# A change to a kernel

A Trainium2 kernel in raw Bass. Each change is traced through the code before it is run; then its result is given, and at the end why.

## The inputs

From the reference program:

~~~python
kernel_name = 'mk_adj_resnorm_d2_adj_64_ac3c1c'
~~~

The reference program's inputs, by name, type and shape:

~~~text
x: float32 [4096, 64]
adj: float32 [4096, 4096]
L0_gnn_W1: float32 [64, 64]
L0_gnn_wih1: float32 [192, 64]
L0_gnn_whh1: float32 [192, 64]
L0_gnn_bih1: float32 [192]
L0_gnn_bhh1: float32 [192]
L0_gnn_W2: float32 [64, 64]
L0_gnn_wih2: float32 [192, 64]
L0_gnn_whh2: float32 [192, 64]
L0_gnn_bih2: float32 [192]
L0_gnn_bhh2: float32 [192]
L1_gnn_weight: float32 [64, 64]
L1_gnn_bias: float32 [64]
~~~

## The kernel

This version passes the check below. Parts that the changes do not touch are left out, as marked.

~~~python
from contextlib import ExitStack
import concourse.bass as bass
from concourse import mybir
F32 = mybir.dt.float32
BF16 = mybir.dt.bfloat16
F16 = mybir.dt.float16
U8 = mybir.dt.uint8
U16 = mybir.dt.uint16
I32 = mybir.dt.int32
U32 = mybir.dt.uint32
ALU = mybir.AluOpType
ACT = mybir.ActivationFunctionType
AX_X = mybir.AxisListType.X
P = 128
N = 4096
D = 64
CW = 512
NCH = N // CW
KT = CW // P
NT = N // P
NP = NT // 2
PW = 2 * CW
SLOTS = 7
NEIGH = 100
GUARD = NT // 2
EDGE_BIT = 7
CODE_ZERO = (1 << EDGE_BIT) + GUARD
CODE_SHIFT = 27
EXP_ONE = 1 << 23
EPS = 1e-5
ROOT = 0.125
SET_POOL = 14
HW = CW // 2
BLK = KT * CW
TRI = (0, 0, 2, 3, 4, 4, 4, 5)
KEPT = range(2, 6)
BY_TURNS = [0, 8, 1, 9, 2, 10, 3, 11, 4, 12, 5, 13, 6, 14, 7, 15]
PAIRS = [list(range(NP)), list(range(NP)),
# ... lines 39 to 42 left out
QUADS = [(slice(0, 2), slice(2, 4), slice(4, 6), slice(6, 8))] * 2 + \
    [(slice(0, 4, 2), slice(4, 6), slice(1, 4, 2), slice(6, 8))] + \
    [(slice(0, 2), slice(4, 6), slice(2, 4), slice(6, 8))] * 4 + \
    [(slice(0, 2), slice(5, 7), slice(2, 4), slice(4, 8, 3))]
NEED = [(8, 12, 16)] * 2 + [(8, 15, 16)] * 5 + [(8, 13, 16)]
TURN = [(0, 10), (0, 11), (0, 12), (0, 13), (1, 8), (1, 9), (1, 10), (1, 11), (1, 12),
        (0, 14), (0, 15)]
LOADS = [(b, q) for b in range(NCH) for q in PAIRS[b]] + [(NCH + s, q) for s, q in TURN] + [(NCH + 1, q) for q in (13, 14, 15)] + \
        [(NCH + s, q) for s in range(2, NCH) for q in range(2 * TRI[NCH - 1 - s], NP)]
LOAD_AT = {pair: n for n, pair in enumerate(LOADS)}
USED = [1 + max(n for n, (g, q) in enumerate(LOADS) if g == step) for step in range(2 * NCH)]
COMBINE = (0, 0, 0, 0, 0, 0, 0, 0)
GATES, SIG, TT, TANH, NEWH, RELU, NODE, TO_MID = 2, 2, 4, 5, 5, 6, 8, 9
FOLD, TO_BF, COUNT, START = 1, 3, 5, 6
KEEP, KEEP_ADD = 9, 10
EARLY = NCH - 2
CHAIN_EARLY = {6: {12: 1, 14: 1}, 7: {9: 1, 12: 1}}
N_EARLY = sum(sum(n.values()) for n in CHAIN_EARLY.values())
ALONG_PAIRS = {1: 12, 2: 12, 3: 12, 4: 12, 5: 12, 6: 13}
FIRST = [NCH * NP, *(NCH * NP + len(TURN) + sum(ALONG_PAIRS[u] for u in range(1, t))
                     for t in range(1, NCH))]
STATE_AT = [FIRST[1] - 1, *(n + SLOTS for n in FIRST[1:NCH - 1]), len(LOADS)]
RES_AT = [FIRST[1], *(n + SLOTS + 3 for n in FIRST[1:NCH - 1]), len(LOADS)]
ALONG = 4
ORDER = [(t - 2, i) for t in range(2, 7) for i in range(ALONG)] + \
# ... lines 68 to 71 left out
GATES_END, NODES_END = [(0, 4), (0, 5)], [(3, 4), (3, 5)]
AT = {block: n for n, block in enumerate(ORDER)}
RING = 5 * ALONG
NODE_AT = {1: 5, 2: 3, 3: 3, 4: 3, 5: 3, 6: 3}
SHARE_AT = {2: (0, 1, 4, 6), 3: (0, 1, 4, 6), 4: (0, 1, 4, 6), 5: (0, 1, 4, 6), 6: (0, 1, 4, 6)}
AHEAD = [(0, 4), (1, 4), (0, 5), (2, 4), (1, 5), (3, 4), (2, 5), (4, 4), (3, 5)]
REST = [block for block in ORDER[RING:] if block not in AHEAD]
PLACES = ["w0", "w1"] + [f"s{i}" for i in range(SLOTS)] + ["m"] + [f"d{i}" for i in range(1, 10)]
AGAIN = ["w0", "w1", "m"] + [f"d{i}" for i in range(1, 10)]
PLACE = {block: ("w0", "w1", "x" if n < 3 * ALONG else "k")[n % 3]
         for n, block in enumerate(ORDER[:RING])}
PLACE.update({block: f"d{n}" for n, block in zip((1, 3, 2, 5, 4, 7, 6, 9, 8), AHEAD)})
PLACE.update({block: (PLACES + AGAIN + AGAIN)[n] for n, block in enumerate(REST)})
BY_DVE = [REST[n] for n in (4, 6, 8, 10, 12, 14, 15, 17, 18, 20, 22, 24, 26, 28, 30, 32, 34)]
BY_ACT = [(0, 0), (0, 1), (0, 2), (0, 3), (1, 0), (1, 1), (1, 2), AHEAD[0]] + \
# ... lines 87 to 90 left out
ACT_EXPANDS = {1: (0, 0, 3), 2: (1, 1, 3), 3: (1, 1, 4), 4: (1, 1, 4), 5: (1, 1, 4),
               6: (1, 1, 3), 7: (1, 1, 2), 8: (1, 1, 3)}
DVE_EXPANDS = {1: (0, 0, 0), 2: (0, 0, 0), 3: (0, 0, 0), 4: (0, 0, 0), 5: (0, 0, 0), 6: (0, 0, 0),
               7: (0, 0, 3), 8: (2, 1, 4)}
ACT_END = (1, 1, 1, 1, 1, 1, 1, 0)
DVE_END = (1, 1, 1, 1, 1, 1, 1, 0)
def place_free(block):
    place = PLACE[block]
    before = [n for n in range(AT[block]) if PLACE[ORDER[n]] == place]
    if place[0] == "d":
        before.append(AT[int(place[1:]) // 2, 1 if int(place[1:]) % 2 else 3])
    return max(before) + 1 if before else 0
PLACE_USED = {f"s{i}": 1 + max(n for n in range(len(LOADS)) if n % SLOTS == i)
# ... lines 104 to 106 left out
AT_BI, AT_BH, AT_BNI, AT_BNH = AT_WT + D, AT_WT + D + 4, AT_WT + D + 8, AT_WT + D + 10
CONSTS = AT_BNH + 2
OUT_ACT = (0, 2, 4)
def tile_step(j, k):
    return 4 * j + 3 - k + (j > 3)
def chain_tiles(first, last):
    return [(n // KT, KT - 1 - n % KT) for n in range(first, last)]
def codes_count(j, k, late=True):
    n = KT * j + KT - 1 - k
    return n + 1 + (N_EARLY if late else 0)
CHAIN = [chain_tiles(*x) for x in ((0, 4), (4, 8), (8, 12), (12, 16), (16, 20), (20, 25), (25, 30),
                                   (30, 32), (32, 32))]
def build(nc, adj_t, x_t, x_pairs, w1, consts, bias, out):
    with ExitStack() as ctx:
        def sb(name, shape, dt):
            return ctx.enter_context(nc.sbuf_tensor(name, shape, dt))
        def sem(name):
            return ctx.enter_context(nc.semaphore(name))
# ... lines 125 to 134 left out
        run = [sb(f"run{i}", [P, N], U8) for i in range(2)]
        s_bf = sb("s_bf", [P, CW], BF16)
        mx = sb("mx", [P, CW], F32)
        m_high = sb("m_high", [P, CW], F32)
        kept = sb("kept", [P, len(KEPT) // 2, CW], F32)
        t_n = sb("t_n", [P, HW], F32)
        rz = sb("rz", [P, CW], F32)
        r_g, z_g = rz[:, 0:HW], rz[:, HW:CW]
        zh = r_g
        n_g = sb("n_g", [P, HW], F32)
        x_res = sb("x_res", [P, HW], F32)
        h_c = sb("h_c", [P, HW], F32)
        sq = sb("sq", [P, KT, D], F32)
        x1s = sb("x1s", [P, KT, 2, D], F32)
        x1, sup_f = x1s[:, :, 0, :], x1s[:, :, 1, :]
        stat = sb("stat", [P, NCH, KT], F32)
        var = sb("var", [P, NCH, KT], F32)
        rstd = sb("rstd", [P, NCH, KT], F32)
        mhalf = sb("mhalf", [P, KT], F32)
        sup_0 = sb("sup_0", [P, 2, KT, 2, D], F16)
        const = sb("const", [P, CONSTS], F32)
        w_rz = [const[:, AT_RZ + i * P:AT_RZ + (i + 1) * P] for i in range(2)]
        w_n = [const[:, AT_N + i * P:AT_N + (i + 1) * P] for i in range(2)]
        w_2 = const[:, AT_W2:AT_W2 + P]
        w_t = const[:, AT_WT:AT_WT + D]
        b_i, b_h = const[:, AT_BI:AT_BI + 4], const[:, AT_BH:AT_BH + 4]
        b_ni, b_nh = const[:, AT_BNI:AT_BNI + 2], const[:, AT_BNH:AT_BNH + 2]
        w_1 = sb("w_1", [P, P], F32)
        b_rz = sb("b_rz", [P, 4], F32)
        ones_f = kept[0:D, 0, 0:P]
        w_max = sb("w_max", [P, 4], F32)
        unscale = sb("unscale", [P, 1], F32)
        w_s, centre_s = kept[0:D, 1, 0:D], kept[:, 1, D:2 * D]
        bias_b = sb("bias_b", [P, KT, D], F32)
        ident2 = sb("ident2", [P, D], F32)
        to_x1s = sb("to_x1s", [P, 2 * P], F32)
        centre = sb("centre", [P, D], F32)
        tri = sb("tri", [P, P], BF16)
        code_bias = sb("code_bias", [P, 1], F32)
        start_bias = sb("start_bias", [P, 1], F32)
        m_acc = [ctx.enter_context(nc.psum_tensor(f"m_acc{i}", [P, CW], F32)) for i in range(2)]
        rz_ps, n_ps = [ctx.enter_context(nc.psum_tensor(name, [P, CW], F32))
                       for name in ("rz_ps", "n_ps")]
        node_ps = rz_ps
        out_ps = [ctx.enter_context(nc.psum_tensor(f"out{i}", [P, CW], F32)) for i in range(4)]
        count_ps, spare_ps = out_ps[0:2], out_ps[3]
        end_ps = out_ps + [m_acc[0], m_acc[1], n_ps, rz_ps]
        def m2_bank(b):
            return out_ps[2 + b % 2]
        def acc_bank(g):
            return m2_bank(2 * NCH - 1 - g) if g in (NCH, NCH + 1) else m_acc[g % 2]
        def kept_part(b):
            half = slice((b % 2) * D, (b % 2 + 1) * D)
            other = slice((1 - b % 2) * D, (2 - b % 2) * D)
            return half, other, (b - KEPT[0]) // 2
        def state_of(g):
            return hx[:, bass.ts(g if g < NCH else 2 * NCH - 1 - g, HW)]
        def block(j, i):
            at = ((NCH - 1 - j) * NCH + NCH - 1 - i) * BLK
            return codes[:, at:at + BLK]
        def dead(n):
            at = ((NCH - 1 - n // 2) * NCH + ALONG + 2 * (n % 2)) * BLK
            return codes[:, at:at + 2 * BLK]
        def weights(j, i):
            place = PLACE[j, i]
            n = int(place[1:] or 0)
            if place[0] == "w":
                return wexp[:, n, :]
            if place[0] == "s":
                return stream[:, n, :].bitcast(BF16)
            if place[0] == "d":
                return dead(n).bitcast(BF16)
            if place == "x":
                return s_in[:, NT * D // 2:].bitcast(BF16)
            if place == "k":
                return kept[:, :, :].rearrange("p a i -> p (a i)").bitcast(BF16)
            return s_mid[:, N // 4:N // 2].bitcast(BF16)
        def support(j):
            if j < 2:
                return sup_0[:, j]
            if j < 6:
                at = dead(0).bitcast(F16)[:, (j - 2) * CW:(j - 1) * CW]
            else:
                at = s_mid[:, 0:CW].bitcast(F16)[:, (j - 6) * CW:(j - 5) * CW]
            return at.rearrange("p (k h d) -> p k h d", h=2, d=D)
        def edges(c, b, first, n):
            at = (c * NCH + b) * BLK + first * CW
            return codes[:, at:at + n * CW]
        def quads(b, which):
            return codes[:, :].bitcast(U16).rearrange(
                "p (c b e) -> p c b e", c=NCH, b=NCH)[:, which, b, :]
        def tile_edges(c, k, dt):
            at = c * NCH * BLK
            return codes[:, at:at + NCH * BLK].bitcast(dt).rearrange(
                "p (b k i) -> p b k i", b=NCH, k=KT)[:, :, k, :]
        def running(n, dt):
            return run[n % 2][:, :].bitcast(dt).rearrange("p (b i) -> p b i", b=NCH)
        def halves(ps):
            return ps[:, :].rearrange("p (k h d) -> p k h d", h=2, d=D)
        def x1b_nodes(i):
            return x1b[:, i * KT * D:(i + 1) * KT * D].rearrange("p (k d) -> p k d", d=D)
        x_in = [sem(f"x_in{i}") for i in range(NCH)]
        w1_in, consts_loaded = sem("w1_in"), sem("consts_loaded")
        adj_in = [sem(f"adj_in{i}") for i in range(SLOTS)]
        pair_used, mask_made, sum_made = sem("pair_used"), sem("mask_made"), sem("sum_made")
        s_bf_made, count_done, start_made = sem("s_bf_made"), sem("count_done"), sem("start_made")
        guarded, run_made, codes_made = sem("guarded"), sem("run_made"), sem("codes_made")
        xw_done, xw_copied = sem("xw_done"), sem("xw_copied")
        high_copied, m_ready = sem("high_copied"), sem("m_ready")
        m2_copied, m2_kept = sem("m2_copied"), sem("m2_kept")
        state_in, rz_done, gates_done = sem("state_in"), sem("rz_done"), sem("gates_done")
        rz_made = sem("rz_made")
        t_made, n_made, d_made, h_made = sem("t_made"), sem("n_made"), sem("d_made"), sem("h_made")
        node_done, s_mid_made = sem("node_done"), sem("s_mid_made")
        x_c_in, sq_made, sums_of_sq = sem("x_c_in"), sem("sq_made"), sem("sums_of_sq")
        var_made, rstd_made, x1_made = sem("var_made"), sem("rstd_made"), sem("x1_made")
        bias_centred, x1b_made = sem("bias_centred"), sem("x1b_made")
        sup_high, sup_made = sem("sup_high"), sem("sup_made")
        by_act, by_dve, block_done = sem("by_act"), sem("by_dve"), sem("block_done")
        half_made, y_made = sem("half_made"), sem("y_made")
        o_by_act, o_by_dve = sem("o_by_act"), sem("o_by_dve")
        out_stored = sem("out_stored")
        set_pool, set_dve, scale_made = sem("set_pool"), sem("set_dve"), sem("scale_made")
        w_max_made, bound_done = sem("w_max_made"), sem("bound_done")
        w_s_done, w_s_made, to_sup_done = sem("w_s_done"), sem("w_s_made"), sem("to_sup_done")
        to_sup_made = sem("to_sup_made")
        blk = ctx.enter_context(nc.Block())
        @blk.sync
        def _(sp):
            def load_x(c):
                at = slice(c * HW, (c + 1) * HW)
                sp.dma_start(hx[:, at], x_pairs[:, at]).then_inc(x_in[c], 16)
            def load(n):
                g, q = LOADS[n]
                if n >= SLOTS:
                    sp.wait_ge(pair_used, n - SLOTS + 1)
                    if n - SLOTS < NCH * NP:
                        sp.wait_ge(mask_made, n - SLOTS + 1)
                sp.dma_start(stream[:, n % SLOTS, :], adj_t[g if g < NCH else 2 * NCH - 1 - g, q])\
                    .then_inc(adj_in[n % SLOTS], 16)
            def state1(g):
                if g > 0:
                    sp.wait_ge(gates_done, g)
                sp.dma_start(mx[D:P, :], x_t[:, bass.ts(g, CW)]).then_inc(state_in, 16)
            def state2(s):
                ch, g = NCH - 1 - s, NCH + s
                sp.wait_ge(gates_done, g)
                if s == 0:
                    sp.wait_ge(h_made, NCH)
                for e in range(2):
                    sp.dma_start(mx[D:P, e * HW:(e + 1) * HW],
                                 state_of(g)[e * D:(e + 1) * D, :]).then_inc(state_in, 16)
            def load_res(s):
                ch, g = NCH - 1 - s, NCH + s
                if s > 0:
                    sp.wait_ge(h_made, g)
                sp.dma_start(x_res[:, :], x_pairs[:, bass.ts(ch, HW)]).then_inc(x_c_in, 16)
            sp.dma_start(w_1[:, :], w1).then_inc(w1_in, 16)
            load_x(0)
# ... lines 294 to 318 left out
            sp.wait_ge(out_stored, 16 * NCH)
        @blk.tensor
        def _(pe):
            def x_w1(c):
                pe.wait_ge(x_in[c], 16)
                if c == 0:
                    pe.wait_ge(w1_in, 16)
                if c >= 2:
                    pe.wait_ge(xw_copied, c - 1)
                for k in range(2):
                    last = nc.tensor.matmul((rz_ps, n_ps)[c % 2][:, k * P:(k + 1) * P],
                                            hx[:, (c * 2 + k) * P:(c * 2 + k + 1) * P],
                                            w_1[:, :], start=True, stop=True)
                last.then_inc(xw_done, 1)
            def pair(n, q, state, to, start, stop):
                for u in range(2):
                    t = 2 * q + u
                    last = nc.tensor.matmul(to[D * u:D * (u + 1), :], state[:, t * D:(t + 1) * D],
                                            stream[:, n % SLOTS, u * CW:(u + 1) * CW],
                                            start=start[u], stop=stop)
                return last
            def product1(b, q):
                n = LOAD_AT[b, q]
                pe.wait_ge(adj_in[n % SLOTS], 16 * (n // SLOTS + 1))
                last = pair(n, q, s_in, m_acc[b % 2], [q == PAIRS[b][0]] * 2, q == PAIRS[b][-1])
                twice = [p for p in PAIRS[b] if p < 2 * TRI[b]]
                if q in twice:
                    first = q == twice[0]
                    pe.wait_ge(s_mid_made, q // 2 + 1)
                    if first:
                        if b == 3:
                            pe.wait_ge(to_sup_made, 4)
                        if b - 2 in KEPT:
                            pe.wait_ge(m2_kept, KEPT.index(b - 2) + 1)
                    last = pair(n, q, s_mid, m2_bank(b), [first] * 2, q == twice[-1] and b in KEPT)
                last.then_inc(pair_used, 1)
            def product2(s, q):
                g, ch = NCH + s, NCH - 1 - s
                n = LOAD_AT[g, q]
                first = s >= 2 and q == 2 * TRI[ch]
                pe.wait_ge(s_mid_made, q // 2 + 1)
                if first:
                    pe.wait_ge(m_ready, s + 5 if s < 4 else s + 7)
                    if ch in KEPT:
                        half, _, at = kept_part(ch)
                        pe.wait_ge(m2_kept, len(KEPT))
                        nc.tensor.matmul(acc_bank(g)[half, :], ident2[half, :], kept[half, at, :],
                                         start=True, stop=False)
                pe.wait_ge(adj_in[n % SLOTS], 16 * (n // SLOTS + 1))
                starts = [first and not (ch in KEPT and ch % 2 == u) for u in range(2)]
                pair(n, q, s_mid, acc_bank(g), starts, n == USED[g] - 1).then_inc(pair_used, 1)
            def count(b):
                pe.wait_ge(s_bf_made, b + 1)
                if b >= 2:
                    pe.wait_ge(start_made, b - 1)
                nc.tensor.matmul(count_ps[b % 2][:, :], tri[:, :], s_bf[:, :],
                                 start=True, stop=True).then_inc(count_done, 1)
            def gates(g):
                layer = g // NCH
                pe.wait_ge(m_ready, g + 1)
                pe.wait_ge(state_in, 16 * (g + 1) if g < NCH else 16 * NCH + 32 * (g - NCH + 1))
                if g > 0:
                    pe.wait_ge(h_made, g)
                    if layer == 0 or g == NCH:
                        pe.wait_ge(s_mid_made, g)
                    else:
                        pe.wait_ge(x1_made, g - NCH)
                for to, w, done in ((rz_ps, w_rz[layer], rz_done), (n_ps, w_n[layer], gates_done)):
                    for part in range(2):
                        for e in range(2):
                            last = nc.tensor.matmul(to[e * D:(e + 1) * D, bass.ts(part, HW)],
                                                    w[:, part * D:(part + 1) * D],
                                                    mx[:, e * HW:(e + 1) * HW],
                                                    start=True, stop=True)
                        if part:
                            last.then_inc(done, 1)
            def node(g):
                layer = g // NCH
                pe.wait_ge(h_made, g + 1)
                if layer:
                    pe.wait_ge(to_sup_made, 4)
                h, rhs, n = (h_c, to_x1s, 2 * D) if layer else (state_of(g), w_2, D)
                to = node_ps[:, 0:KT * n].rearrange("p (e k n) -> p k e n", e=2, n=n)
                for k in range(2):
                    last = nc.tensor.matmul(to[:, k], h[:, k * P:(k + 1) * P], rhs[:, :],
                                            start=True, stop=True)
                last.then_inc(node_done, 1)
            def share(j, i):
                first, last_j = j == 0, j == NCH - 1
                pe.wait_ge(sup_made, j + 1)
                if (j, i) in BY_DVE:
                    pe.wait_ge(by_dve, BY_DVE.index((j, i)) + 1)
                else:
                    pe.wait_ge(by_act, BY_ACT.index((j, i)) + 1)
                if first:
                    if i < 2:
                        pe.wait_ge(start_made, NCH)
                    elif i < 4:
                        pe.wait_ge(m_ready, NCH + 4 - i)
                    elif i < 6:
                        pe.wait_ge(m_ready, 2 * NCH - 5 + i)
                    elif i == 6:
                        pe.wait_ge(t_made, 2 * 2 * NCH)
                    else:
                        pe.wait_ge(x1_made, NCH)
                w, half = weights(j, i), support(j)
                for t in range(KT):
                    for k in range(KT):
                        last = nc.tensor.matmul(end_ps[i][:, t * P:(t + 1) * P],
                                                w[:, k * CW + t * P:k * CW + (t + 1) * P],
                                                half[:, k, :, :], start=first and t + k == 0,
                                                stop=last_j and t + k == 2 * KT - 2)
                last.then_inc(block_done, 1)
            def pass1(b):
                for q in range(NP):
                    if q == 0 and b >= 2:
                        pe.wait_ge(m_ready, b - 1)
                    if b == 0 and q % 2 == 0:
                        if 0 < q < NP - 2:
                            x_w1(q // 2 + 1)
                        pe.wait_ge(xw_copied, q // 2 + 1)
                    product1(b, PAIRS[b][q])
                    if b == 0 and q == 1:
                        x_w1(1)
                    if b == 0 and q == 11:
                        pe.wait_ge(w_max_made, 1)
                        nc.tensor.matmul(spare_ps[:, 0:1], ones_f[:, :], w_max[0:D, 0:1],
                                         start=True, stop=True).then_inc(bound_done, 1)
                    if b > 0:
                        if q == GATES:
                            gates(b - 1)
                        if q == COUNT:
                            count(b - 1)
                        if q == NODE:
                            node(b - 1)
                    if b == 1 and q == 3:
                        pe.wait_ge(scale_made, 1)
                        nc.tensor.matmul(spare_ps[0:D, 0:D], w_t[0:D, :], centre_s[0:D, :],
                                         start=True, stop=True).then_inc(w_s_done, 1)
                    if b == 1 and q == 11:
                        pe.wait_ge(w_s_made, 1)
                        for rows in (slice(0, D), slice(D, P)):
                            last = nc.tensor.matmul(spare_ps[rows, D:2 * D], centre[0:D, :],
                                                    w_s[:, :], start=True, stop=True)
                        last.then_inc(to_sup_done, 1)
            x_w1(0)
            pe.wait_ge(set_pool, SET_POOL)
            for b in range(NCH):
                pass1(b)
            for n, (s, q) in enumerate(TURN):
                product2(s, q)
                if n == 1:
# ... lines 471 to 475 left out
            def chunk2(t, first):
                gates(NCH + t - 1)
                for n in range(ALONG_PAIRS[t] + 1):
                    if n == NODE_AT[t]:
                        node(NCH + t - 1)
                    if t >= 2 and n in SHARE_AT[t]:
                        share(t - 2, SHARE_AT[t].index(n))
                    if n < ALONG_PAIRS[t]:
                        g, q = LOADS[first + n]
                        product2(g - NCH, q)
# ... lines 486 to 489 left out
                    gates(2 * NCH - 2 + GATES_END.index(ORDER[n]))
                if ORDER[n] in NODES_END:
                    node(2 * NCH - 2 + NODES_END.index(ORDER[n]))
                share(*ORDER[n])
        @blk.scalar
        def _(act):
            def high(g):
                act.wait_ge(pair_used, USED[g])
                if g > 0:
                    act.wait_ge(m_ready, g)
                if g - 1 in KEPT:
                    act.wait_ge(m2_kept, KEPT.index(g - 1) + 1)
                nc.scalar.activation(m_high[0:D, :], acc_bank(g)[D:P, :], ACT.Copy)\
                    .then_inc(high_copied, 1)
            def keep_copy(b):
                half, other, _ = kept_part(b)
                act.wait_ge(pair_used, USED[b])
                act.wait_ge(m_ready, b + 1)
                nc.scalar.activation(m_high[half, :], m2_bank(b)[other, :], ACT.Copy)\
                    .then_inc(m2_copied, 1)
            def to_bf(b):
                act.wait_ge(sum_made, 6 * (b + 1))
                if b > 0:
                    act.wait_ge(count_done, b)
                nc.scalar.activation(s_bf[:, :], sums[:, 0:CW // 2].bitcast(U8), ACT.Copy)\
                    .then_inc(s_bf_made, 1)
            def sigmoids(g):
                layer = g // NCH
                for part in range(2):
                    act.wait_ge(rz_done, g + 1)
                    if g > 0:
                        act.wait_ge(d_made, 3 * g)
                    nc.scalar.activation(rz[:, bass.ts(part, HW)], rz_ps[:, bass.ts(part, HW)],
                                         ACT.Sigmoid,
                                         bias=b_rz[:, 2 * layer + part:2 * layer + part + 1])\
                        .then_inc(rz_made, 1)
            def tanh(g):
                layer = g // NCH
                act.wait_ge(t_made, 2 * (g + 1))
                nc.scalar.activation(n_g[:, :], t_n[:, :], ACT.Tanh,
                                     bias=b_ni[:, layer:layer + 1]).then_inc(n_made, 1)
            def relu(g):
                act.wait_ge(d_made, 3 * (g + 1))
                nc.scalar.activation(state_of(g), t_n[:, :], ACT.Relu).then_inc(h_made, 1)
            def to_s_mid(c):
                act.wait_ge(node_done, c + 1)
                nc.scalar.activation(s_mid[:, bass.ts(c, KT * D)], node_ps[:, 0:KT * D], ACT.Copy)\
                    .then_inc(s_mid_made, 1)
            def start_run(b):
                act.wait_ge(count_done, b + 1)
                nc.scalar.activation(run[0][:, bass.ts(b, CW)], count_ps[b % 2][:, :], ACT.Relu,
                                     bias=start_bias[:, :]).then_inc(start_made, 1)
            def square(s):
                act.wait_ge(node_done, NCH + s + 1)
                if s > 0:
                    act.wait_ge(sums_of_sq, s)
                nc.scalar.activation(sq[:, :, :], halves(node_ps)[:, :, 0, :], ACT.Square,
                                     scale=ROOT).then_inc(sq_made, 1)
            def split_high(s):
                act.wait_ge(x1_made, s + 1)
                if s == 2:
                    act.wait_ge(block_done, AT[0, 3] + 1)
                if s == 6:
                    act.wait_ge(pair_used, len(LOADS))
                nc.scalar.activation(support(s)[:, :, 0, :], sup_f, ACT.Copy).then_inc(sup_high, 1)
            def expand(j, i):
                act.wait_ge(codes_made, codes_count(j, 0))
                if place_free((j, i)):
                    act.wait_ge(block_done, place_free((j, i)))
                if PLACE[j, i] in PLACE_USED:
                    act.wait_ge(pair_used, PLACE_USED[PLACE[j, i]])
                nc.scalar.activation(weights(j, i).bitcast(U16), block(j, i), ACT.Relu,
                                     bias=code_bias[:, :], scale=float(P)).then_inc(by_act, 1)
            act.wait_ge(set_pool, SET_POOL)
            act.wait_ge(set_dve, 3)
            for b in range(1, NCH):
                for q in range(NP):
# ... lines 567 to 591 left out
            def expand_next(n):
                nonlocal made
                for _ in range(n):
                    expand(*BY_ACT[made])
                    made += 1
# ... lines 597 to 608 left out
            for i in range(NCH):
                act.wait_ge(y_made, i + 1)
                nc.scalar.activation(ysq[:, i], y[:, i], ACT.Square, scale=ROOT)\
                    .then_inc(sq_made, 1)
                expand_next(ACT_END[i])
                if i - 2 in OUT_ACT:
                    b = i - 2
                    act.wait_ge(rstd_made, NCH + b + 1)
                    for k in range(KT):
                        last = nc.scalar.activation(o_n[:, b, k, :], y[:, b, k, :],
                                                    ACT.Copy, scale=rstd[:, b, k:k + 1])
                    last.then_inc(o_by_act, 1)
        @blk.gpsimd
        def _(pool):
# ... lines 623 to 642 left out
            def to_rstd(n, r):
                pool.wait_ge(var_made, n + 1)
                nc.gpsimd.tensor_tensor(rstd[:, r, :], var[:, r, :], mhalf[:, :], ALU.pow)                    .then_inc(rstd_made, 1)
# ... lines 646 to 650 left out
        def _(dve):
            def xw_copy(c):
                dve.wait_ge(xw_done, c + 1)
                at = s_in[:, c * KT * D:(c + 1) * KT * D]
                nc.vector.tensor_copy(
                    at.rearrange("p (h k d) -> p k h d", h=2, k=2),
                    (rz_ps, n_ps)[c % 2][:, 0:KT * D].rearrange("p (k h d) -> p k h d", h=2, k=2))\
                    .then_inc(xw_copied, 1)
            def weight_max():
                dve.wait_ge(consts_loaded, 16 * 2)
                nc.vector.tensor_reduce(w_max[0:D, 0:1], w_t[0:D, :], AX_X, ALU.max,
                                        apply_absolute_value=True).then_inc(w_max_made, 1)
            def constants():
                dve.wait_ge(bound_done, 1)
# ... lines 665 to 667 left out
                nc.vector.tensor_scalar(w_max[:, 2:3].bitcast(I32), w_max[:, 1:2].bitcast(I32),
                                        0x7F800000, None, ALU.bitwise_and).then_inc(set_dve, 1)
                nc.vector.tensor_tensor(b_rz[:, :], b_i, b_h, ALU.add)\
                    .then_inc(set_dve, 1)
                dve.wait_ge(set_dve, 2)
                nc.vector.tensor_scalar(w_max[:, 3:4].bitcast(I32), w_max[:, 2:3].bitcast(I32),
                                        -1.0, 254.0 * EXP_ONE, ALU.mult, ALU.add)\
                    .then_inc(set_dve, 1)
                dve.wait_ge(set_pool, SET_POOL)
                nc.vector.tensor_tensor(centre[:, :], centre[:, :], ident2[:, :], ALU.add)\
                    .then_inc(set_dve, 1)
                dve.wait_ge(set_dve, 5)
# ... lines 680 to 683 left out
            def centre_bias():
                nc.vector.tensor_reduce(stat[:, 0, :], bias_b[:, :, :], AX_X, ALU.add)\
                    .then_inc(bias_centred, 1)
                dve.wait_ge(bias_centred, 1)
                nc.vector.tensor_scalar(stat[:, 1, :], stat[:, 0, :], -1.0 / D, None, ALU.mult)\
                    .then_inc(bias_centred, 1)
                dve.wait_ge(bias_centred, 2)
                nc.vector.tensor_tensor(bias_b[:, :, :], bias_b[:, :, :],
                                        stat[:, 1, :].unsqueeze(2).to_broadcast([P, KT, D]),
                                        ALU.add).then_inc(bias_centred, 1)
            def mask(b, q):
                n, p = b * NP + q, PAIRS[b][q]
                dve.wait_ge(adj_in[n % SLOTS], 16 * (n // SLOTS + 1))
                nc.vector.tensor_scalar(edges(p // 2, b, 2 * (p % 2), 2), stream[:, n % SLOTS, :],
                                        0.0, None, ALU.not_equal).then_inc(mask_made, 1)
            def sum_quads(b, part):
                to = sums.rearrange("p (c e) -> p c e", c=2)
                dve.wait_ge(mask_made, b * NP + NEED[b][part])
                if part == 0:
                    if b > 0:
                        dve.wait_ge(s_bf_made, b)
                    left, right = quads(b, QUADS[b][0]), quads(b, QUADS[b][1])
                else:
                    dve.wait_ge(sum_made, 6 * b + part)
                    left, right = to, quads(b, QUADS[b][part + 1])
                nc.vector.tensor_tensor(to, left, right, ALU.add).then_inc(sum_made, 1)
            def fold_sums(b):
                for step, n in enumerate((2 * CW, CW, CW // 2)):
                    dve.wait_ge(sum_made, 6 * b + 3 + step)
                    nc.vector.tensor_tensor(sums[:, 0:n], sums[:, 0:n], sums[:, n:2 * n], ALU.add)\
                        .then_inc(sum_made, 1)
            def guard(late):
                dve.wait_ge(start_made, NCH if late else EARLY)
                at = run[0][:, EARLY * CW:] if late else run[0][:, 0:EARLY * CW]
                nc.vector.tensor_scalar(at.bitcast(U16), at.bitcast(U16), float(GUARD * 257),
                                        None, ALU.add).then_inc(guarded, 1)
            def chain(j, k, late=True):
                c, n, i = NCH - 1 - j, tile_step(j, k), codes_count(j, k, late)
                to = slice(0, NCH) if KT * j + KT - 1 - k >= N_EARLY else \
                    slice(EARLY, NCH) if late else slice(0, EARLY)
                if n == 0:
                    dve.wait_ge(guarded, 2 if late else 1)
# ... lines 726 to 728 left out
                if (j, k) != (NCH - 1, 0):
                    nc.vector.tensor_tensor(running(n + 1, U16)[:, to], running(n, U16)[:, to],
                                            tile_edges(c, k, U16)[:, to], ALU.subtract)\
                        .then_inc(run_made, 1)
                    dve.wait_ge(run_made, i + (j > 3))
                at = tile_edges(c, k, U32)[:, to]
                nc.vector.scalar_tensor_tensor(at, at, EDGE_BIT, running(n, U32)[:, to],
                                               ALU.logical_shift_left, ALU.bitwise_or)\
                    .then_inc(codes_made, 1)
                if (j, k) == (3, 0):
                    dve.wait_ge(codes_made, i)
                    nc.vector.tensor_scalar(run[(n + 2) % 2][:, :], run[(n + 1) % 2][:, :],
                                            float(GUARD), None, ALU.max).then_inc(run_made, 1)
            def keep_add(b):
                half, _, at = kept_part(b)
                dve.wait_ge(m2_copied, KEPT.index(b) + 1)
                nc.vector.tensor_tensor(kept[half, at, :], m2_bank(b)[half, :], m_high[half, :],
                                        ALU.add).then_inc(m2_kept, 1)
            def combine(g):
                dve.wait_ge(pair_used, USED[g])
                dve.wait_ge(high_copied, g + 1)
                if g > 0:
                    dve.wait_ge(gates_done, g)
                nc.vector.tensor_tensor(mx[0:D, :], acc_bank(g)[0:D, :], m_high[0:D, :], ALU.add)\
                    .then_inc(m_ready, 1)
            def n_input(g):
                layer = g // NCH
                dve.wait_ge(rz_made, 2 * g + 1)
                dve.wait_ge(gates_done, g + 1)
                if g > 0:
                    dve.wait_ge(h_made, g)
                nc.vector.scalar_tensor_tensor(t_n[:, :], n_ps[:, 0:HW], b_nh[:, layer:layer + 1],
                                               r_g, ALU.add, ALU.mult).then_inc(t_made, 1)
                dve.wait_ge(t_made, 2 * g + 1)
                nc.vector.tensor_tensor(t_n[:, :], t_n[:, :], n_ps[:, HW:CW], ALU.add)\
                    .then_inc(t_made, 1)
            def new_h(g):
                dve.wait_ge(rz_made, 2 * g + 2)
                dve.wait_ge(t_made, 2 * g + 2)
                nc.vector.tensor_tensor(zh, state_of(g), z_g, ALU.mult).then_inc(d_made, 1)
                dve.wait_ge(n_made, g + 1)
                nc.vector.scalar_tensor_tensor(t_n[:, :], z_g, -1.0, n_g[:, :], ALU.add, ALU.mult)\
                    .then_inc(d_made, 1)
                dve.wait_ge(d_made, 3 * g + 2)
                nc.vector.tensor_tensor(t_n[:, :], zh, t_n[:, :], ALU.subtract).then_inc(d_made, 1)
            def residual(g):
                dve.wait_ge(d_made, 3 * (g + 1))
                dve.wait_ge(x_c_in, 16 * (g - NCH + 1))
                dve.wait_ge(node_done, g)
                nc.vector.scalar_tensor_tensor(h_c[:, :], t_n[:, :], 0.0, x_res[:, :],
                                               ALU.max, ALU.add).then_inc(h_made, 1)
            early = 0
            xw_copy(0)
            for b in range(NCH):
                for q in range(NP):
                    if b > 0 and q == COMBINE[b]:
                        combine(b - 1)
                    mask(b, q)
                    if b == 0 and q % 2 == 1 and q < NP - 1:
                        xw_copy(q // 2 + 1)
                    if q + 1 in NEED[b]:
                        sum_quads(b, NEED[b].index(q + 1))
                    if b == 0 and q == 9:
                        weight_max()
# ... lines 793 to 813 left out
                    if b == 1 and q == 13:
                        dve.wait_ge(to_sup_done, 1)
                        for e in range(2):
                            rows = slice(e * D, (e + 1) * D)
                            nc.vector.tensor_copy(to_x1s[rows, e * P:e * P + D], centre[rows, :])\
                                .then_inc(to_sup_made, 1)
                            nc.vector.tensor_copy(to_x1s[rows, e * P + D:(e + 1) * P],
                                                  spare_ps[rows, D:2 * D]).then_inc(to_sup_made, 1)
            def sum_squares(n, r, src):
                dve.wait_ge(sq_made, n + 1)
                if n > 0:
                    dve.wait_ge(var_made, min(n, NCH))
                nc.vector.tensor_reduce(stat[:, r, :], src, AX_X, ALU.add).then_inc(sums_of_sq, 1)
            def add_eps(n, r):
                dve.wait_ge(sums_of_sq, n + 1)
                nc.vector.tensor_scalar(var[:, r, :], stat[:, r, :], EPS, None, ALU.add)                    .then_inc(var_made, 1)
            def make_x1s(s):
                dve.wait_ge(rstd_made, s + 1)
                if s > 0:
                    dve.wait_ge(sup_made, s)
                    dve.wait_ge(x1b_made, s)
                nc.vector.tensor_tensor(x1s[:, :, :, :].rearrange("p k h d -> p k (h d)"),
                                        node_ps[:, :].rearrange("p (k n) -> p k n", k=KT),
                                        rstd[:, 0, :].unsqueeze(2).to_broadcast([P, KT, 2 * D]),
                                        ALU.mult).then_inc(x1_made, 1)
            def add_bias(s):
                dve.wait_ge(x1_made, s + 1)
                dve.wait_ge(bias_centred, 3)
                if s == NCH // 2:
                    dve.wait_ge(block_done, 1 + max(n for n in range(RING) if PLACE[ORDER[n]] == "x"))
                nc.vector.tensor_tensor(x1b_nodes(s), x1, bias_b[:, :, :], ALU.add)\
                    .then_inc(x1b_made, 1)
            def split_low(s):
                dve.wait_ge(sup_high, s + 1)
                nc.vector.tensor_tensor(support(s)[:, :, 1, :], sup_f, support(s)[:, :, 0, :],
                                        ALU.subtract).then_inc(sup_made, 1)
            def expand(j, i):
                dve.wait_ge(codes_made, codes_count(j, 0))
                if place_free((j, i)):
                    dve.wait_ge(block_done, place_free((j, i)))
                if PLACE[j, i] in PLACE_USED:
                    dve.wait_ge(pair_used, PLACE_USED[PLACE[j, i]])
                nc.vector.tensor_scalar(weights(j, i).bitcast(U16), block(j, i), float(P),
                                        -float(P * CODE_ZERO), ALU.mult, ALU.add)\
                    .then_inc(by_dve, 1)
            made = 0
            def expand_next(n):
                nonlocal made
                for _ in range(n):
                    expand(*BY_DVE[made])
                    made += 1
# ... lines 865 to 867 left out
            new_h(NCH - 1)
            guard(True)
            for j, k in CHAIN[0]:
                chain(j, k)
# ... lines 872 to 893 left out
            def scale_out(i):
                dve.wait_ge(rstd_made, NCH + i + 1)
                nc.vector.tensor_tensor(o_n[:, i], y[:, i],
                                        rstd[:, i, :].unsqueeze(2).to_broadcast([P, KT, D]),
                                        ALU.mult).then_inc(o_by_dve, 1)
            def end_part(i, part):
                return halves(end_ps[i])[:, :, part, :]
            for i in range(NCH + 2):
                if i < NCH:
                    dve.wait_ge(block_done, AT[NCH - 1, i] + 1)
                    nc.vector.scalar_tensor_tensor(x1b_nodes(i), end_part(i, 0), unscale[:, 0:1],
                                                   x1b_nodes(i), ALU.mult, ALU.add)\
                        .then_inc(half_made, 1)
                if 1 <= i <= NCH:
                    sum_squares(NCH + i - 1, i - 1, ysq[:, i - 1])
                if i < NCH:
                    dve.wait_ge(half_made, i + 1)
                    nc.vector.scalar_tensor_tensor(y[:, i], end_part(i, 1), unscale[:, 0:1],
                                                   x1b_nodes(i), ALU.mult, ALU.add)\
                        .then_inc(y_made, 1)
                    expand_next(DVE_END[i])
# ... lines 915 to 918 left out
def kernel(x, adj, L0_gnn_W1, L0_gnn_wih1, L0_gnn_whh1, L0_gnn_bih1, L0_gnn_bhh1, L0_gnn_W2,
# ... lines 920 to 927 left out
    consts = np.zeros((P, CONSTS), np.float32)
    for i, (wih, whh, bi, bh) in enumerate((
            (L0_gnn_wih1, L0_gnn_whh1, L0_gnn_bih1, L0_gnn_bhh1),
            (L0_gnn_wih2, L0_gnn_whh2, L0_gnn_bih2, L0_gnn_bhh2))):
# ... lines 932 to 936 left out
        for e in range(2):
            rows = slice(e * D, (e + 1) * D)
            for part in range(2):
                consts[rows, AT_BI + 2 * i + part] = bi[part * D:(part + 1) * D]
                consts[rows, AT_BH + 2 * i + part] = bh[part * D:(part + 1) * D]
            consts[rows, AT_BNI + i], consts[rows, AT_BNH + i] = bi[P:3 * D], bh[P:3 * D]
    for e in range(2):
        consts[e * D:(e + 1) * D, AT_W2 + e * D:AT_W2 + (e + 1) * D] = L0_gnn_W2
# ... lines 945 to 947 left out
    arrays = {
# ... lines 949 to 954 left out
        "bias": np.tile(np.asarray(L1_gnn_bias), (P, KT)),
    }
    nc = bacc.Bacc("TRN2", target_bir_lowering=False, num_devices=1, dynamic_dma_scratch_size=1024)
    aps = {name: nc.dram_tensor(f"in_{name}", a.shape, mybir.dt.from_np(a.dtype),
                                kind="ExternalInput").ap() for name, a in arrays.items()}
    out = nc.dram_tensor("out_nodes", (N, D), F32, kind="ExternalOutput").ap()
# ... lines 961 to 964 left out
~~~

## The check

Each version is built for the chip and then run in the instruction-level simulator with its race detector on. The run must end, and the outputs must be finite and agree with the reference within bounds. A version can fail by a data race, a semaphore race, a deadlock, NaN or inf, wrong values, a read of memory that it has not written, or a refusal by the build. The simulator fills memory that was never written with NaN and refuses most reads of bytes that still belong to an earlier tile.

## Change 1, to the kernel above

~~~diff
--- before.py
+++ after.py
@@ -175,6 +175,7 @@
         m_acc = [ctx.enter_context(nc.psum_tensor(f"m_acc{i}", [P, CW], F32)) for i in range(2)]
         rz_ps, n_ps = [ctx.enter_context(nc.psum_tensor(name, [P, CW], F32))
                        for name in ("rz_ps", "n_ps")]
+        r_ps, z_ps, nh_ps, ni_ps = rz_ps[:, 0:HW], n_ps[:, 0:HW], rz_ps[:, HW:CW], n_ps[:, HW:CW]
         node_ps = rz_ps
         out_ps = [ctx.enter_context(nc.psum_tensor(f"out{i}", [P, CW], F32)) for i in range(4)]
         count_ps, spare_ps = out_ps[0:2], out_ps[3]
@@ -383,15 +384,20 @@
                         pe.wait_ge(s_mid_made, g)
                     else:
                         pe.wait_ge(x1_made, g - NCH)
-                for to, w, done in ((rz_ps, w_rz[layer], rz_done), (n_ps, w_n[layer], gates_done)):
-                    for part in range(2):
-                        for e in range(2):
-                            last = nc.tensor.matmul(to[e * D:(e + 1) * D, bass.ts(part, HW)],
-                                                    w[:, part * D:(part + 1) * D],
-                                                    mx[:, e * HW:(e + 1) * HW],
-                                                    start=True, stop=True)
-                        if part:
-                            last.then_inc(done, 1)
+                for e in range(2):
+                    for part, to in enumerate((rz_ps, n_ps)):
+                        last = nc.tensor.matmul(to[e * D:(e + 1) * D, 0:HW],
+                                                w_rz[layer][:, part * D:(part + 1) * D],
+                                                mx[:, e * HW:(e + 1) * HW], start=True, stop=True)
+                last.then_inc(rz_done, 1)
+                for e in range(2):
+                    for part, to in enumerate((rz_ps, n_ps)):
+                        rows = slice((1 - part) * D, (2 - part) * D)
+                        last = nc.tensor.matmul(to[e * D:(e + 1) * D, HW:CW],
+                                                w_n[layer][rows, part * D:(part + 1) * D],
+                                                mx[rows, e * HW:(e + 1) * HW],
+                                                start=True, stop=True)
+                last.then_inc(gates_done, 1)
             def node(g):
                 layer = g // NCH
                 pe.wait_ge(h_made, g + 1)
@@ -419,6 +425,7 @@
                         pe.wait_ge(m_ready, 2 * NCH - 5 + i)
                     elif i == 6:
                         pe.wait_ge(t_made, 2 * 2 * NCH)
+                        pe.wait_ge(rz_made, 2 * 2 * NCH)
                     else:
                         pe.wait_ge(x1_made, NCH)
                 w, half = weights(j, i), support(j)
@@ -519,8 +526,7 @@
                     act.wait_ge(rz_done, g + 1)
                     if g > 0:
                         act.wait_ge(d_made, 3 * g)
-                    nc.scalar.activation(rz[:, bass.ts(part, HW)], rz_ps[:, bass.ts(part, HW)],
-                                         ACT.Sigmoid,
+                    nc.scalar.activation(rz[:, bass.ts(part, HW)], (r_ps, z_ps)[part], ACT.Sigmoid,
                                          bias=b_rz[:, 2 * layer + part:2 * layer + part + 1])\
                         .then_inc(rz_made, 1)
             def tanh(g):
@@ -757,10 +763,10 @@
                 dve.wait_ge(gates_done, g + 1)
                 if g > 0:
                     dve.wait_ge(h_made, g)
-                nc.vector.scalar_tensor_tensor(t_n[:, :], n_ps[:, 0:HW], b_nh[:, layer:layer + 1],
+                nc.vector.scalar_tensor_tensor(t_n[:, :], nh_ps, b_nh[:, layer:layer + 1],
                                                r_g, ALU.add, ALU.mult).then_inc(t_made, 1)
                 dve.wait_ge(t_made, 2 * g + 1)
-                nc.vector.tensor_tensor(t_n[:, :], t_n[:, :], n_ps[:, HW:CW], ALU.add)\
+                nc.vector.tensor_tensor(t_n[:, :], t_n[:, :], ni_ps, ALU.add)\
                     .then_inc(t_made, 1)
             def new_h(g):
                 dve.wait_ge(rz_made, 2 * g + 2)
~~~

### Trace

1. Hunks in diff order.
- Names: `r_ps = rz_ps[:, 0:HW]`, `z_ps = n_ps[:, 0:HW]`, `nh_ps = rz_ps[:, HW:CW]`, `ni_ps = n_ps[:, HW:CW]`. HW = 256, CW = 512, and each tensor is 2 KiB per partition.
- `gates`: the r and z products now go to columns 0:256 of two tensors. The n products go to columns 256:512, with K = 64 instead of 128.
- `share`, i == 6: adds `pe.wait_ge(rz_made, 2 * 2 * NCH)`.
- `sigmoids`: reads `(r_ps, z_ps)[part]`.
- `n_input`: reads `nh_ps`, then `ni_ps`.

2. Shapes and banks. `rz_ps` and `n_ps` are `[P, CW]` F32, so 512 × 4 = 2048 bytes, one bank each. The eight PSUM tensors (m_acc ×2, rz_ps, n_ps, out ×4) take the eight banks. No allocation is added. Each matmul output is 64 partitions × 256 columns, inside one bank.

3. First group in `gates`. The trips are e=0: r to `rz_ps[0:64, 0:256]`, z to `n_ps[0:64, 0:256]`; e=1: r to `rz_ps[64:128, 0:256]`, z to `n_ps[64:128, 0:256]`. Weights are `w_rz[layer][:, part * D:(part + 1) * D]`, columns 0:64 for r and 64:128 for z, as before. `rz_done` rises once on the last of the four. Matmuls complete in program order, so it covers all four.

4. Second group. Part 0: rows = slice(64, 128), weights `w_n[layer][64:128, 0:64]`, moving `mx[64:128, ...]`, output `rz_ps[..., 256:512]`. Part 1: rows = slice(0, 64), weights `w_n[layer][0:64, 64:128]`, moving `mx[0:64, ...]`, output `n_ps[..., 256:512]`. Is the correct half of K kept? `combine` writes the message into `mx[0:D, :]`, and `state1`/`state2` load the state into `mx[D:P, :]`. The part 0 result gets `b_nh` and is multiplied by `r_g`, so it is the hidden term and must depend only on state rows. Part 1 is the input term, from message rows. `consts` starts as zeros, but lines 932 to 936, which fill the weights, are left out. The use of both results makes the dropped halves zero, so the values hold.

5. Operand legality. Stationary and moving operands both start at partition 64 or both at 0, and outputs start at 0 or 64. These are legal tile positions. The two row tiles alternate, and the Trainium skill's PSUM page says different row tiles must not write one bank × quadrant at once. Part 0 always goes to bank `rz_ps`, part 1 always to bank `n_ps`, so the K = 64 pairs do not meet. The K = 128 products before them span both row groups.

6. Written bits. `start=True` on columns 256:512 clears the bits of the whole bank in those quadrants, but not the data. The r and z groups are single matmuls already complete, so no later accumulation depends on the cleared bits. `r_ps` and `z_ps` keep their values.

7. What do ScalarE and TensorE do between `rz_done` and `gates_done`? Take g = 0. TensorE completes z for e=1 and `rz_done` becomes 1. With no wait between the loops, it issues nh into `rz_ps[0:64, 256:512]`, ni into `n_ps[0:64, 256:512]`, then nh and ni for partitions 64:128. ScalarE holds at `act.wait_ge(rz_done, g + 1)`, passes at 1, and reads `rz_ps[:, 0:256]` over all 128 partitions, then `n_ps[:, 0:256]`. Nothing makes TensorE wait for `rz_made` before the nh matmuls, and nothing makes ScalarE wait for `gates_done`. So the nh writes and the r sigmoid read sit in the same bank and the same quadrants, unordered. The columns are disjoint.

8. Does disjointness of columns help? The PSUM page of the Trainium skill states that a TensorE write and a ScalarE read in one bank × quadrant at once collide even at disjoint columns, and that the guard must be by bank × quadrant. Before the change both sigmoids read bank `rz_ps` while TensorE wrote only `n_ps` after `rz_done`; the layout kept the two engines apart. The swap removes that separation.

9. Is the overlap merely possible? ScalarE is released by the very matmul after which the four n matmuls follow directly. Four products of 256 columns take time, and the ScalarE read starts during them unless ScalarE is late. At g = 7 and g = 15 the same two lines run, with the same missing wait. In sixteen gate steps an overlap is close to sure.

10. VectorE against ScalarE. `n_input` waits `rz_made, 2 * g + 1` and `gates_done, g + 1`, then reads `nh_ps` in bank `rz_ps`. ScalarE may then be reading `z_ps` in bank `n_ps`: different banks. The second VectorE instruction waits only `t_made, 2 * g + 1` and reads `ni_ps` in bank `n_ps`. The wait for `rz_made, 2 * g + 2` comes later, in `new_h`. The z sigmoid may still be reading `n_ps`, so this is a second unordered same-bank pair, read against read. The z sigmoid started right after r, so whether these two reads overlap in time depends on timing.

11. Reuse by later TensorE writes. `gates(g)` for g > 0 waits `h_made, g`. That follows `relu(g - 1)` or `residual(g - 1)`, each after `d_made, 3 * g`; `new_h` waited `rz_made, 2 * g`, so the z read of `n_ps` is over. `node(g)` writes `rz_ps` after `h_made, g + 1`, which implies both t_made steps, so `nh_ps` has been read.

12. `share` at i = 6 uses `end_ps[6] = n_ps`. It waits `t_made, 32` and now `rz_made, 32`: 16 steps × 2 sigmoids = 32, so the value is reachable. Does the wait form a cycle? The last sigmoid needs `rz_done` 16, from `gates(15)`, and `t_made` 32 already needs `gates_done` 16. The new wait asks nothing of `share` itself. At i = 7, `rz_ps` is guarded by `x1_made, NCH`, which lies after `node(15)`.

13. Do other printed parts already share a bank between engines without order? `high` reads `acc_bank(g)` and `combine` follows `high_copied`. `keep_add` follows `m2_copied`. `count` alternates banks and waits `start_made`. `make_x1s` comes after `square` by the sums_of_sq, var_made and rstd_made chain. The printed remainder keeps one engine at a time in a bank, so the pair in step 7 is new with this change. `product1` and `constants` are partly among the marked gaps and decide nothing here.

14. Weighing. Arithmetic, slices, counts and deadlock close. The fault met first is at the first gate step: TensorE writes nh into bank `rz_ps` while ScalarE reads r from it, ordered by nothing. The read-read pair in step 10 ranks second. By byte ranges alone the accesses are disjoint, and a detector working only on bytes would let them through; a PSUM bank conflict counts as a race in this check. The forecast is a data race by bank conflict in `gates` against `sigmoids`.

Verdict before the run: it fails with a data race (chance of passing: 30 in 100).

### Result

The version failed with a data race.

~~~text
PsumBankConflict: PSUM bank conflict (core 0): Activation READ(rz_ps) and the earlier PE WRITE(rz_ps) both use PSUM bank 2, partitions 0-31, and nothing orders them: the earlier instruction is PE instruction #60 and engine Activation is only synchronized with PE instructions through #59.
Prior Instruction I-787 :  PE Matmult out=[dt.float32@rz_ps_set+256:[[512, 64], [1, 256]]] in=[dt.float32@mx_set+32768:[[512, 64], [1, 256]], dt.float32@const_set+46080:[[716, 64], [1, 64]]] start_tensor_calc=True stop_tensor_calc=True tile_size=(64, 64) tile_position=(64, 0) 
Current Instruction I-3042 : ACT Activation wait:S[rz_done]>=1 out=[dt.float32@rz_set:[[512, 128], [1, 256]]] in=[dt.float32@rz_ps_set:[[512, 128], [1, 256]], dt.float32@b_rz_set:[[4, 128], [1, 1]], 1, 0] func=ActivationFunctionType.Sigmoid  update:S[rz_made]++1
~~~

## Trying a fix

Step 7 found it: the write at `rz_ps_set+256`, tile_position (64, 0), is the first hidden n product, PE #60; the Sigmoid's `S[rz_done]>=1` covers only #59. ScalarE must await `gates_done`; the second read of `n_input`, step 10's pair, must await the z sigmoid.

~~~diff
--- before.py
+++ after.py
@@ -525,4 +525,5 @@
                 for part in range(2):
                     act.wait_ge(rz_done, g + 1)
+                    act.wait_ge(gates_done, g + 1)
                     if g > 0:
                         act.wait_ge(d_made, 3 * g)
@@ -767,4 +768,5 @@
                                                r_g, ALU.add, ALU.mult).then_inc(t_made, 1)
                 dve.wait_ge(t_made, 2 * g + 1)
+                dve.wait_ge(rz_made, 2 * g + 2)
                 nc.vector.tensor_tensor(t_n[:, :], t_n[:, :], ni_ps, ALU.add)\
                     .then_inc(t_made, 1)
~~~

`gates_done` rises on the last of the eight products, so both sigmoids follow every write of that step. `rz_made` at `2 * g + 2` puts the z read of `n_ps` before the `ni_ps` read. TensorE raises `gates_done` without a further wait, and the z sigmoid needs nothing from the current `n_input`, so neither wait closes a cycle. The split banks and K = 64 products stay. The remaining risk is a hidden bank conflict or wrong weight rows in left-out lines. Chance of passing: 88 in 100.

The patched version passed the check.

The run bears out that, with both waits in, no bank conflict is reported; the `rz_made` wait was not tested alone, and the patched version was not run on a chip. The patch cures the fault. The try's "must await `gates_done`" is too strict: a TensorE wait for `rz_made` before the second loop of products would also order the sigmoids and the n products; it was not tried. The patch gives up the overlap of the sigmoids with the n products and keeps the split banks and K = 64 products. The `rz_done` wait in `sigmoids` and the `rz_made` wait in `share` are now redundant.

## Why change 1 failed

The deciding rule is in the message and in the Trainium skill's PSUM page: order accesses by bank × quadrant, disjoint columns included. Before the change both sigmoids read `rz_ps`, while after `rz_done` the gate products wrote only `n_ps`; separate banks protected them.

A chip would be harmed if the accesses overlap: that page measures PSUM_COLLISION, status 1004, and wrong data in the reads. This kernel was not run on one.

The trace in hindsight. Steps 7 and 8 decided it, and both hold.
One remark in step 13 is false: `product1` is printed whole; of what it uses, part of the `PAIRS` table and some declarations are left out. It does not touch the verdict.
Step 4 rested on left-out lines 932 to 936 for the zero halves of `w_n`; the patched version keeps the K = 64 products and passes, which supports it. Step 9's near-certain overlap in time was not measured. Step 7 left the z sigmoid against the ni writes in `n_ps` without a finding of its own; the `gates_done` wait covers it too. Step 10's second pair, VectorE and ScalarE both reading `n_ps`, was not reported by a run; the patched version orders it with the new `rz_made` wait.

To carry over. When gate outputs are regrouped across PSUM banks, check for each early semaphore whether later matmuls write any columns of a bank and quadrant that its reader opens, and whether two reading engines now share a bank and quadrant, with nothing ordering the two.
